# A change to a kernel

A Trainium2 kernel in raw Bass. Each change is traced through the code before it is run; then its result is given, and at the end why.

## The inputs

From the reference program:

~~~python
kernel_name = 'mk_recurrent_d2_jaxref_r4_2d5036'
~~~

The reference program's inputs, by name, type and shape:

~~~text
L0_attn_x: float32 [8, 1024, 256]
L0_attn_W: float32 [256, 768]
L0_ffn_gate_w: float32 [8, 256]
L0_ffn_wg: float32 [8, 256, 64]
L0_ffn_wu: float32 [8, 256, 64]
L0_ffn_wd: float32 [8, 64, 256]
L1_attn_W_qkv: float32 [256, 768]
L1_attn_W_out: float32 [256, 256]
L1_attn_b_out: float32 [256]
L1_ffn_attn_mask: bool [1024, 1024]
L1_ffn_Wg: float32 [256, 16]
L1_ffn_Wq: float32 [16, 256, 64]
L1_ffn_bq: float32 [16, 64]
L1_ffn_Wkv: float32 [16, 256, 128]
L1_ffn_bkv: float32 [16, 128]
L1_ffn_Wo: float32 [16, 64, 256]
L1_ffn_bo: float32 [256]
L1_ffn_ln_g: float32 [256]
L1_ffn_ln_b: float32 [256]
~~~

## The kernel

This version passes the check below. Parts that the changes do not touch are left out, as marked.

~~~python
from contextlib import ExitStack
import concourse.bass as bass
from concourse import mybir
F32 = mybir.dt.float32
F32R = mybir.dt.float32r
BF16 = mybir.dt.bfloat16
I32 = mybir.dt.int32
U32 = mybir.dt.uint32
ALU = mybir.AluOpType
ACT = mybir.ActivationFunctionType
AX_X = mybir.AxisListType.X
P = 128
# ... lines 13 to 20 left out
def program(nc, x, W, gate_w, wg, wu, wd, W_qkv, W_out, b_out, ln_g, ln_b, out):
    z = Names()
    z.B, z.L, z.D = x.shape
# ... lines 24 to 29 left out
    z.SLOTS = z.TILES + z.E
# ... lines 31 to 35 left out
    with ExitStack() as whole:
# ... lines 37 to 44 left out
        z.before = sb("before", [P, P], BF16)
# ... lines 46 to 84 left out
def mm3(nc, out, lhs, rhs, first, last, **kw):
    nc.tensor.matmul(out, lhs[0], rhs[0], start=first, stop=False, **kw)
    nc.tensor.matmul(out, lhs[0], rhs[1], start=False, stop=False, **kw)
    return nc.tensor.matmul(out, lhs[1], rhs[0], start=False, stop=last, **kw)
def first_layer(nc, z, W, gate_w, wg, wu, wd):
    KD, D, E, NK, NV = z.KD, z.D, z.E, z.NK, z.NV
    UT = 2
    UNITS = z.TILES // UT
    ROW = z.L // (UT * P)
    SLOTS = 2 * ROW
    CU = CT // UT
    X_SLOTS, TWO = 4, 2
    V_LAG = ROW + 2
# ... lines 98 to 100 left out
    with ExitStack() as ctx:
# ... lines 102 to 143 left out
        m2 = sb("m2", [P, 2, KD, D], F32R)
        kv2 = sb("kv2", [P, TWO, 2, KD, NV], F32R)
        zsum = sb("zsum", [P, SLOTS, UT])
        zinv = sb("zinv", [P, SLOTS, UT])
        zeros = z.res[:, z.TILES - 1]
        t_ps = ps("t1_ps", [P, KD, UT * P])
        q_ps = ps("q1_ps", [P, KD, UT * P])
        k_ps = ps("k1_ps", [P, UT, 512])
        m_ps = ps("m1_ps", [P, KD, D])
        ks_ps = ps("ks1_ps", [P, 512])
        v_ps = ps("v1_ps", [P, UT, 512])
        count_ps = k_ps[:, 0, NK:NK + (CT + 1) * E]
        g = sems("w_loaded gate_loaded moe_w_loaded blank consts gate_turned rounded split step zeroed zeros_stored "
                 "stats_done halves_met diff_squared var_found var_ready rstd_ready shift_ready xn_ready xn_rounded "
                 "xn_split t_ready t_rounded t_split k_ready k_exp k_capped k_full k_read k_rounded k_split k_added q_ready q_exp "
                 "q_capped q_full q_rounded q_split best_found ties_found ties_ranked lead_found picked counted "
                 "row_based row_masked row_found row_ready row_kept base_moved sums_done m_rounded m_split kv_ready "
                 "kv_rounded kv_split v_ready zsum_ready zinv_ready rows_ready")
        x_loaded = [ctx.enter_context(nc.semaphore(f"xa_loaded{i}")) for i in range(X_SLOTS)]
        scattered = [ctx.enter_context(nc.semaphore(f"scattered{i}")) for i in range(SLOTS)]
        block = ctx.enter_context(nc.Block())
        x_units = z.x.rearrange("b (n u p) d -> (b n) p u d", u=UT, p=P)
        def there(n, least=0):
            return not isinstance(n, int) or least <= n < UNITS
        at = lambda i, ahead: (i + ahead) % SLOTS
        def chunk_counted(n, i, r):
            if (i - COUNT_LAG) % CU == 0 and there(n - COUNT_LAG):
                c = r * (SLOTS // CU) + (i - COUNT_LAG) // CU
                return c, (i - COUNT_LAG) // CU % TWO
            return None
        def row_closed(n, i, r):
            if (i - 1) % ROW == 0 and there(n - ROW - 1):
                return r * TWO + (i - 1) // ROW - 1, ((i - 1) // ROW - 1) % TWO
            return None
        run = lambda eng, first, step, last: pipeline(eng, first, step, last, UNITS, SLOTS)
        FREE = UNITS + 2 - V_LAG
        assert FREE % 2 == 0 and FREE + V_LAG > UNITS - CU + COUNT_LAG
        by_turns = lambda n: isinstance(n, int) and n >= FREE
        v_bank = lambda n: k_ps if by_turns(n) and n % 2 else v_ps
        gate_ps = v_ps[:, 0, 0:KD * E].rearrange("p (k e) -> p k e", e=E)
        weights = ((z.wq[:], w_s[:, :, 0:D]), (z.wkg[:, :, :, 0:D], w_s[:, :, D:2 * D]), (z.wkg[:, :, :, D:NK], gate_ps),
                   (z.wv[:], w_s[:, :, 2 * D:3 * D]))
        SPLITS = len(weights)
        @block.sync
        def _(sp):
            def step(n, i, r):
                m = n + 5
                if there(m):
                    if there(m, X_SLOTS):
                        sp.wait_ge(g["xn_ready"], m - X_SLOTS + 1)
                    sp.dma_start(xa[:, at(i, 5) % X_SLOTS], x_units[m]).then_inc(x_loaded[at(i, 5) % X_SLOTS], 16)
                if isinstance(m, int) and m == 1:
                    sp.dma_start(w_s[:], W.rearrange("(k p) n -> p k n", p=P)).then_inc(g["w_loaded"], 16)
                    sp.dma_start(gate_s, gate_w).then_inc(g["gate_loaded"], 16)
                if isinstance(m, int) and m == 4:
                    for k in range(KD):
                        for half, src in ((0, wg), (1, wu)):
                            sp.dma_start(z.wgu[:, k, :, half * z.DE:(half + 1) * z.DE],
                                         src[:, k * P:(k + 1) * P, :].rearrange("e p d -> p e d")).then_inc(g["moe_w_loaded"], 16)
                    for half in range(2):
                        sp.dma_start(z.wdn[half * z.DE:(half + 1) * z.DE], wd.rearrange("e d h -> d e h")).then_inc(g["moe_w_loaded"], 16)
                    sp.wait_ge(g["zeroed"], 1)
                    for e in range(E):
                        sp.dma_start(z.sorted_dram.ap()[e * z.REGION:e * z.REGION + P, :], zeros).then_inc(g["zeros_stored"], 16)
            run(sp, -5, step, UNITS - 1)
            sp.wait_ge(g["moe_w_loaded"], 16 * (2 * KD + 2))
            sp.wait_ge(g["zeros_stored"], 16 * E)
        @block.tensor
        def _(pe):
            def turn(n, i):
                if there(n):
                    pe.wait_ge(g["xn_ready"], n + 1)
                    if there(n, 1):
                        pe.wait_ge(g["t_split"], n)
                    for k in range(KD):
                        for t in range(UT):
                            m = nc.tensor.transpose(t_ps[:, k, t * P:(t + 1) * P], xn[:, i, t, k * P:(k + 1) * P], z.ident[:])
                    m.then_inc(g["t_ready"], 1)
            def q(n, i, r):
                if there(n):
# ... lines 224 to 232 stand in the diff
                                    [xt2[:, i % TWO, a, k, :] for a in range(2)], j == 0 and k == 0, k == KD - 1, skip_group_check=True)
                    m.then_inc(g["q_ready"], 1)
            def keys(n, i, r):
                if there(n):
                    if there(n, 1):
                        pe.wait_ge(g["k_read"], n)
                    before = chunk_counted(n - 1, (i - 1) % SLOTS, r if i else r - 1)
                    if before:
                        pe.wait_ge(g["base_moved"], before[0] + 1)
                    for t in range(UT):
                        for k in range(KD):
                            m = mm3(nc, k_ps[:, t, 0:NK], [xt2[:, i % TWO, a, k, t * P:(t + 1) * P] for a in range(2)],
                                    [z.wkg[:, a, k, :] for a in range(2)], k == 0, k == KD - 1, skip_group_check=True)
                        if t == 0:
                            count(n, i, r)
                    m.then_inc(g["k_ready"], 1)
            def count(n, i, r):
                counted = chunk_counted(n, i, r)
                if counted:
                    c, s = counted
                    pe.wait_ge(g["picked"], c + 1)
                    flat = pick[:, s].rearrange("p t e -> p (t e)")
                    m = nc.tensor.matmul(count_ps[:, 0:CT * E], z.before[:], flat, start=not there(n), stop=False, skip_group_check=True)
                    for d in range(1, CT):
                        nc.tensor.matmul(count_ps[:, d * E:CT * E], z.ones_b[:], flat[:, 0:(CT - d) * E], start=False, stop=False,
                                         skip_group_check=True)
                    for t in range(CT):
                        m = nc.tensor.matmul(count_ps[:, CT * E:], z.ones_b[:], pick[:, s, t, :], start=False,
                                             stop=(t == CT - 1), skip_group_check=True)
                    m.then_inc(g["counted"], 1)
            def sums(n, i, r):
                if there(n):
                    pe.wait_ge(g["xn_split"], n + 1)
# ... lines 266 to 272 stand in the diff
                        for j in range(KD):
                            m = mm3(nc, m_ps[:, j, :], [xn2[:, i % TWO, a, t, j * P:(j + 1) * P] for a in range(2)], kk,
                                    st and j == 0, en, skip_group_check=True)
                    if last:
                        pe.wait_ge(g["k_added"], 2 * n + 2)
                        for j in range(KD):
                            m = nc.tensor.matmul(ks_ps[:, 2 * j:2 * j + 2], k_sum[:, i // ROW, j * P:(j + 1) * P], z.ones[:],
                                                 start=j == 0, stop=True, skip_group_check=True)
                    m.then_inc(g["sums_done"], 1)
            def kv(n, i, r):
                closed = row_closed(n, i, r)
# ... lines 284 to 294 stand in the diff
                if there(n):
                    if i % ROW == 0:
                        pe.wait_ge(g["kv_split"], r * TWO + i // ROW + 1)
                    pe.wait_ge(g["q_split"], n + 1)
                    if by_turns(n) and n > FREE:
                        if n == FREE + 1:
                            pe.wait_ge(g["k_read"], UNITS)
                            pe.wait_ge(g["base_moved"], UNITS // CU)
                        pe.wait_ge(g["rows_ready"], UT * (n - 1))
                    elif there(n, 1):
                        pe.wait_ge(g["rows_ready"], UT * n)
                    for t in range(UT):
                        for j in range(KD):
                            m = mm3(nc, v_bank(n)[:, t, 0:NV], [qt2[:, i, a, j, t * P:(t + 1) * P] for a in range(2)],
                                    [kv2[:, i // ROW, a, j, :] for a in range(2)], j == 0, j == KD - 1)
                    m.then_inc(g["v_ready"], 1)
            def step(n, i, r):
                turn(n + 1, at(i, 1))
                if isinstance(n, int) and n == 0:
                    pe.wait_ge(g["split"], SPLITS + 6)
                q(n, i, r)
                keys(n, i, r)
                if not there(n):
                    count(n, i, r)
                sums(n - 1, at(i, -1), r if i else r - 1)
                kv(n, i, r)
                values(n - V_LAG, at(i, -V_LAG), r if i >= V_LAG else r - 1)
            pe.wait_ge(g["consts"], 6)
            pe.wait_ge(g["gate_loaded"], 16)
            for k in range(KD):
                t = nc.tensor.transpose(gate_ps[:, k], gate_s[:, k * P:(k + 1) * P], z.ident[0:E, 0:E])
            t.then_inc(g["gate_turned"], 1)
            run(pe, -1, step, UNITS - 1 + V_LAG)
        @block.scalar
        def _(act):
            def norm_apply(n, i):
                if there(n):
                    act.wait_ge(g["shift_ready"], n + 1)
                    if there(n, SLOTS):
                        act.wait_ge(scattered[i], (n - i) * (16 * UT // SLOTS))
                    for t in range(UT):
                        m = nc.scalar.activation(xn[:, i, t, :], xa[:, i % X_SLOTS, t, :], ACT.Identity,
                                                 bias=shift[:, i % X_SLOTS, t:t + 1], scale=rstd[:, i % X_SLOTS, t:t + 1])
                    m.then_inc(g["xn_ready"], 1)
            def round_xn(n, i):
                if there(n):
                    act.wait_ge(g["xn_ready"], n + 1)
                    if there(n, TWO):
                        act.wait_ge(g["sums_done"], n - TWO + 1)
                    nc.scalar.activation(xn2[:, i % TWO, 0], xn[:, i], ACT.Copy).then_inc(g["xn_rounded"], 1)
            def round_turned(n, i):
                if there(n):
                    act.wait_ge(g["t_ready"], n + 1)
                    nc.scalar.activation(xt2[:, i % TWO, 0], t_ps[:], ACT.Copy).then_inc(g["t_rounded"], 1)
            def exp_q(n, i):
                if there(n):
                    act.wait_ge(g["q_ready"], n + 1)
                    if there(n, TWO):
                        act.wait_ge(g["q_split"], n - TWO + 1)
                    nc.scalar.activation(qf[:, i % TWO], q_ps[:], ACT.Exp).then_inc(g["q_exp"], 1)
            def exp_keys(n, i):
                if there(n):
                    act.wait_ge(g["k_ready"], n + 1)
                    if there(n, TWO):
                        act.wait_ge(g["k_split"], n - TWO + 1)
                    nc.scalar.activation(kf[:, i % TWO], k_ps[:, :, 0:D], ACT.Exp).then_inc(g["k_exp"], 1)
            def round_q(n, i):
                if there(n):
                    act.wait_ge(g["q_full"], n + 1)
                    nc.scalar.activation(qt2[:, i, 0], qf[:, i % TWO], ACT.Copy).then_inc(g["q_rounded"], 1)
            def round_keys(n, i):
                if there(n):
                    act.wait_ge(g["k_full"], n + 1)
                    if there(n, TWO):
                        act.wait_ge(g["sums_done"], n - TWO + 1)
                    nc.scalar.activation(k2[:, i % TWO, 0], kf[:, i % TWO], ACT.Copy).then_inc(g["k_rounded"], 1)
            def round_sums(n, i, r):
                closed = row_closed(n, i, r)
                if closed:
                    act.wait_ge(g["sums_done"], n - 1)
                    nc.scalar.activation(m2[:, 0], m_ps[:], ACT.Copy).then_inc(g["m_rounded"], 1)
                    nc.scalar.activation(kv2[:, closed[1], 0, :, D:NV], ks_ps[:, 0:2 * KD].rearrange("p (j c) -> p j c", c=2),
                                         ACT.Copy).then_inc(g["m_rounded"], 1)
            def round_kv(n, i, r):
# ... lines 379 to 385 stand in the diff
                    if isinstance(n, int) and n == UNITS - 1:
                        act.wait_ge(g["zeros_stored"], 16 * E)
                    for t in range(UT):
                        nc.scalar.activation(z.res[:, bass.ds(UT * n + t, 1), :], v_bank(n)[:, t, 0:D].unsqueeze(1), ACT.Copy,
                                             scale=zinv[:, i, t:t + 1]).then_inc(g["rows_ready"], 1)
            def step(n, i, r):
                round_sums(n, i, r)
                round_turned(n + 1, at(i, 1))
                scale_rows(n - V_LAG - 1, at(i, -V_LAG - 1))
                exp_q(n, i)
                norm_apply(n + 2, at(i, 2))
                exp_keys(n, i)
                round_q(n, i)
                round_xn(n, i)
                round_keys(n, i)
                round_kv(n, i, r)
            act.wait_ge(g["w_loaded"], 16)
            for dst, src in weights:
                if src is gate_ps:
                    act.wait_ge(g["gate_turned"], 1)
                nc.scalar.activation(dst[:, 0], src, ACT.Copy).then_inc(g["rounded"], 1)
            run(act, -2, step, UNITS + V_LAG)
        @block.vector
        def _(dve):
            def norm_stats(n, i):
                if there(n):
                    s = i % X_SLOTS
                    dve.wait_ge(x_loaded[s], (n - s) * (16 // X_SLOTS) + 16)
                    for t in range(UT):
                        nc.vector.bn_stats(stats[:, s, t], xa[:, s, t, :]).then_inc(g["stats_done"], 1)
            def meet_halves(n, i):
                if there(n):
                    s = i % X_SLOTS
                    dve.wait_ge(g["stats_done"], UT * n + UT)
                    nc.vector.tensor_tensor(pair[:, s], stats[:, s, :, 1:3], stats[:, s, :, 4:6], ALU.add).then_inc(g["halves_met"], 1)
                    nc.vector.tensor_tensor(diff[:, s], stats[:, s, :, 1], stats[:, s, :, 4], ALU.subtract).then_inc(g["halves_met"], 1)
            def square_difference(n, i):
                if there(n):
                    s = i % X_SLOTS
                    dve.wait_ge(g["halves_met"], 2 * n + 2)
                    nc.vector.scalar_tensor_tensor(diff_sq[:, s], diff[:, s], 0.25, diff[:, s], ALU.mult, ALU.mult).then_inc(g["diff_squared"], 1)
                    nc.vector.tensor_scalar(neg_mean[:, s], pair[:, s, :, 0], -0.5, None, ALU.mult)
            def variance(n, i):
                if there(n):
                    s = i % X_SLOTS
                    dve.wait_ge(g["diff_squared"], n + 1)
                    nc.vector.scalar_tensor_tensor(var[:, s], pair[:, s, :, 1], 1.0 / D, diff_sq[:, s], ALU.mult, ALU.add).then_inc(g["var_found"], 1)
            def variance_eps(n, i):
                if there(n):
                    s = i % X_SLOTS
                    dve.wait_ge(g["var_found"], n + 1)
                    nc.vector.tensor_scalar(var_eps[:, s], var[:, s], LN_EPS, None, ALU.add).then_inc(g["var_ready"], 1)
            def split_turned(n, i):
                if there(n):
                    dve.wait_ge(g["t_rounded"], n + 1)
                    nc.vector.tensor_tensor(xt2[:, i % TWO, 1], t_ps[:], xt2[:, i % TWO, 0].bitcast(F32), ALU.subtract).then_inc(g["t_split"], 1)
            def cap_q(n, i):
                if there(n):
                    f = qf[:, i % TWO]
                    dve.wait_ge(g["q_exp"], n + 1)
                    nc.vector.tensor_scalar(f, f, 1.0, None, ALU.min).then_inc(g["q_capped"], 1)
            def fill_q(n, i):
                if there(n):
                    f = qf[:, i % TWO]
                    dve.wait_ge(g["q_capped"], n + 1)
                    nc.vector.scalar_tensor_tensor(f, q_ps[:], 0.0, f, ALU.max, ALU.add).then_inc(g["q_full"], 1)
            def cap_keys(n, i):
                if there(n):
                    f = kf[:, i % TWO]
                    dve.wait_ge(g["k_exp"], n + 1)
                    nc.vector.tensor_scalar(f, f, 1.0, None, ALU.min).then_inc(g["k_capped"], 1)
            def fill_keys(n, i):
                if there(n):
                    f = kf[:, i % TWO]
                    dve.wait_ge(g["k_capped"], n + 1)
                    nc.vector.scalar_tensor_tensor(f, k_ps[:, :, 0:D], 0.0, f, ALU.max, ALU.add).then_inc(g["k_full"], 1)
                    nc.vector.tensor_copy(logit[:, i // CU % TWO, i % CU * UT:i % CU * UT + UT, :], k_ps[:, :, D:NK]).then_inc(g["k_read"], 1)
            def add_keys(n, i, t):
                if there(n):
                    rows = k_sum[:, i // ROW]
                    if t == 0:
                        dve.wait_ge(g["k_full"], n + 1)
                    if i % ROW == 0:
                        if t == 0:
                            if there(n, SLOTS):
                                dve.wait_ge(g["sums_done"], n - ROW)
                            nc.vector.tensor_tensor(rows, kf[:, i % TWO, 0], kf[:, i % TWO, 1], ALU.add).then_inc(g["k_added"], 2)
                    else:
                        dve.wait_ge(g["k_added"], 2 * n + t)
                        nc.vector.tensor_tensor(rows, rows, kf[:, i % TWO, t], ALU.add).then_inc(g["k_added"], 1)
            def split_keys(n, i):
                if there(n):
                    dve.wait_ge(g["k_rounded"], n + 1)
                    nc.vector.tensor_tensor(k2[:, i % TWO, 1], kf[:, i % TWO], k2[:, i % TWO, 0].bitcast(F32), ALU.subtract).then_inc(g["k_split"], 1)
            def route_and_place(n, i, r):
                routed = (r * (SLOTS // CU) + i // CU + 1, i // CU % TWO) if there(n) and i % CU == CU - 1 else None
                counted = chunk_counted(n, i, r)
                if counted:
                    c, s = counted
                    dve.wait_ge(g["counted"], c + 1)
                    if not (isinstance(c, int) and c == 0):
                        dve.wait_ge(g["base_moved"], c)
                    nc.vector.tensor_tensor(row[:, s], count_ps[:, 0:CT * E].rearrange("p (t e) -> p t e", e=E),
                                            z.next_row[:].unsqueeze(1).to_broadcast([P, CT, E]), ALU.add).then_inc(g["row_based"], 1)
                if routed:
                    rc, rs = routed
                    dve.wait_ge(g["k_read"], n + 1)
                    nc.vector.tensor_reduce(best[:, rs], logit[:, rs], AX_X, ALU.max).then_inc(g["best_found"], 1)
                if counted:
                    dve.wait_ge(g["row_based"], c + 1)
                    nc.vector.tensor_tensor(z.next_row[:], count_ps[:, CT * E:], z.next_row[:], ALU.add).then_inc(g["base_moved"], 1)
                    nc.vector.tensor_tensor(row[:, s], row[:, s], pick[:, s], ALU.mult).then_inc(g["row_masked"], 1)
                if routed:
                    dve.wait_ge(g["best_found"], rc)
                    nc.vector.tensor_tensor(tied[:, rs], logit[:, rs], best[:, rs].unsqueeze(2).to_broadcast([P, CT, E]), ALU.is_equal).then_inc(g["ties_found"], 1)
                if counted:
                    dve.wait_ge(g["row_masked"], c + 1)
                    nc.vector.tensor_reduce(row_f[:, s], row[:, s], AX_X, ALU.add).then_inc(g["row_found"], 1)
                if routed:
                    dve.wait_ge(g["ties_found"], rc)
                    nc.vector.tensor_tensor(tied[:, rs], tied[:, rs], z.first_rank[:], ALU.mult).then_inc(g["ties_ranked"], 1)
                if counted:
                    dve.wait_ge(g["row_found"], c + 1)
                    nc.vector.tensor_copy(row_u[:, (i - COUNT_LAG) // CU % (SLOTS // CU)], row_f[:, s]).then_inc(g["row_ready"], 1)
                if routed:
                    dve.wait_ge(g["ties_ranked"], rc)
                    nc.vector.tensor_reduce(lead[:, rs], tied[:, rs], AX_X, ALU.max).then_inc(g["lead_found"], 1)
                if counted:
                    nc.vector.tensor_copy(z.place[:, bass.ds(CT * c, CT)], row_f[:, s]).then_inc(g["row_kept"], 1)
                if routed:
                    dve.wait_ge(g["lead_found"], rc)
                    nc.vector.tensor_tensor(pick[:, rs], tied[:, rs], lead[:, rs].unsqueeze(2).to_broadcast([P, CT, E]), ALU.is_equal).then_inc(g["picked"], 1)
            def keep_pick(n, i, r):
                if there(n) and i % CU == CU - 1:
                    rc = r * (SLOTS // CU) + i // CU + 1
                    dve.wait_ge(g["picked"], rc)
                    nc.vector.tensor_copy(z.chosen[:, bass.ds(CT * rc - CT, CT), :], pick[:, i // CU % TWO])
            def split_sums(n, i, r):
                closed = row_closed(n, i, r)
                if closed:
                    b, s = closed
                    dve.wait_ge(g["m_rounded"], 2 * b + 2)
                    nc.vector.tensor_tensor(m2[:, 1], m_ps[:], m2[:, 0].bitcast(F32), ALU.subtract).then_inc(g["m_split"], 1)
                    nc.vector.tensor_tensor(kv2[:, s, 1, :, D:NV], ks_ps[:, 0:2 * KD].rearrange("p (j c) -> p j c", c=2),
                                            kv2[:, s, 0, :, D:NV].bitcast(F32), ALU.subtract).then_inc(g["m_split"], 1)
            def split_kv(n, i, r):
                closed = row_closed(n, i, r)
# ... lines 533 to 539 stand in the diff
                    nc.vector.tensor_scalar(zsum[:, i], v_bank(n)[:, :, D], Z_EPS, 2.0, ALU.add, ALU.mult).then_inc(g["zsum_ready"], 1)
            def invert_divisors(n, i):
                if there(n):
                    dve.wait_ge(g["zsum_ready"], n + 1)
                    nc.vector.reciprocal(zinv[:, i], zsum[:, i]).then_inc(g["zinv_ready"], 1)
            def split_weights():
                for k, (dst, src) in enumerate(weights):
                    dve.wait_ge(g["rounded"], k + 1)
                    nc.vector.tensor_tensor(dst[:, 1], src, dst[:, 0].bitcast(F32), ALU.subtract).then_inc(g["split"], 1)
                dve.wait_ge(g["consts"], 6)
                for dst, src in ((z.ones, ones_s[:, 0:2]), (z.ones_b, ones_s), (z.before, tri_s), (z.causal, causal_s),
                                 (z.ident_b, z.ident[:]), (z.slot_id, ids[:])):
                    nc.vector.tensor_copy(dst[:], src).then_inc(g["split"], 1)
            links = 0
            def link(ins):
                nonlocal links
                links += 1
                ins.then_inc(g["step"], 1)
                dve.wait_ge(g["step"], links)
            shape = [P, z.SLOTS, E]
            of_slots = lambda v: v[:].unsqueeze(2).to_broadcast(shape)
            of_experts = lambda v: v[:].unsqueeze(1).to_broadcast(shape)
            spare = w_s[:].rearrange("p k n -> p (k n)")
            past = spare[:, 0:z.SLOTS * E].rearrange("p (s e) -> p s e", e=E)
            def table_experts():
                dve.wait_ge(g["base_moved"], UNITS // CU)
                link(nc.vector.tensor_tensor(held[:], z.next_row[:], z.region0[:], ALU.subtract))
                link(nc.vector.tensor_scalar(held[:], held[:], float(P - 1), None, ALU.add))
                link(nc.vector.tensor_copy(held_i[:], held[:]))
                link(nc.vector.tensor_scalar(tiles_i[:], held_i[:], P.bit_length() - 1, None, ALU.arith_shift_right))
                link(nc.vector.tensor_copy(tiles[:], tiles_i[:]))
                link(nc.vector.memset(one_col[:], 1.0))
                link(nc.vector.tensor_tensor_scan(ends[:], one_col[:], tiles[:], 0.0, ALU.mult, ALU.add))
                link(nc.vector.scalar_tensor_tensor(z.moved[:], ends[:], float(-P), z.next_row[:], ALU.mult, ALU.add))
            def table_owners():
                link(nc.vector.memset(change[:, E - 1:E], 0.0))
                link(nc.vector.tensor_tensor(change[:, 0:E - 1], z.moved[:, 1:E], z.moved[:, 0:E - 1], ALU.subtract))
                link(nc.vector.tensor_tensor(past, of_experts(ends), of_slots(z.slot_id), ALU.is_le))
                link(nc.vector.tensor_reduce(owner[:], past, AX_X, ALU.add))
            def table_offsets():
                link(nc.vector.tensor_tensor(past, past, of_experts(change), ALU.mult))
                link(nc.vector.tensor_reduce(offset[:], past, AX_X, ALU.add))
            def table_rows():
                link(nc.vector.tensor_scalar(real[:], owner[:], float(E), None, ALU.is_lt))
                link(nc.vector.tensor_scalar(offset[:], offset[:], z.moved[:, 0:1], None, ALU.add))
                link(nc.vector.scalar_tensor_tensor(first_row[:], z.slot_id[:], float(P), offset[:], ALU.mult, ALU.add))
                link(nc.vector.tensor_tensor(first_row[:], first_row[:], real[:], ALU.mult))
                link(nc.vector.tensor_copy(z.row_i[:], first_row[:]))
                link(nc.vector.tensor_scalar(owner[:], owner[:], float(E - 1), None, ALU.min))
                link(nc.vector.tensor_copy(z.owners_i[:], owner[:]))
            tables = {UNITS + 2: table_owners, UNITS + 3: table_offsets, UNITS + 4: table_rows}
            def step(n, i, r):
                late, ahead = (n - V_LAG - 1, at(i, -V_LAG - 1)), (n + 3, at(i, 3))
                if isinstance(n, int) and n == -1:
                    split_weights()
                base_divisors(*late)
                add_keys(n - 1, at(i, -1), 0)
                split_keys(n - 1, at(i, -1))
                add_keys(n - 1, at(i, -1), 1)
                invert_divisors(*late)
                split_sums(n, i, r)
                split_turned(n + 1, at(i, 1))
                norm_stats(*ahead)
                cap_q(n, i)
                meet_halves(*ahead)
                fill_q(n, i)
                square_difference(*ahead)
                cap_keys(n, i)
                variance(*ahead)
                fill_keys(n, i)
                variance_eps(*ahead)
                route_and_place(n, i, r)
                if isinstance(n, int) and n == UNITS + 1:
                    table_experts()
                split_kv(n, i, r)
                keep_pick(n, i, r)
                if isinstance(n, int) and n in tables:
                    tables[n]()
            run(dve, -3, step, UNITS + V_LAG)
            dve.wait_ge(g["row_kept"], UNITS // CU)
        @block.gpsimd
        def _(pool):
            def norm_scale(n, i):
                if there(n):
                    s = i % X_SLOTS
                    pool.wait_ge(g["var_ready"], n + 1)
                    nc.gpsimd.tensor_tensor(rstd[:, s], var_eps[:, s], z.neg_half[:, 0:UT], ALU.pow).then_inc(g["rstd_ready"], 1)
                    pool.wait_ge(g["rstd_ready"], n + 1)
                    nc.gpsimd.tensor_tensor(shift[:, s], neg_mean[:, s], rstd[:, s], ALU.mult).then_inc(g["shift_ready"], 1)
            def split_xn(n, i):
                if there(n):
                    pool.wait_ge(g["xn_rounded"], n + 1)
                    s = i % TWO
                    nc.gpsimd.tensor_tensor(xn2[:, s, 1], xn[:, i], xn2[:, s, 0].bitcast(F32), ALU.subtract).then_inc(g["xn_split"], 1)
            def split_q(n, i):
                if there(n):
                    pool.wait_ge(g["q_rounded"], n + 1)
                    nc.gpsimd.tensor_tensor(qt2[:, i, 1], qf[:, i % TWO], qt2[:, i, 0].bitcast(F32), ALU.subtract).then_inc(g["q_split"], 1)
            def placed(n, i, r):
                if there(n):
                    pool.wait_ge(g["row_ready"], r * (SLOTS // CU) + i // CU + 1)
            def scatter(n, i):
                if there(n):
                    for t in range(UT):
                        k = i % CU * UT + t
                        nc.gpsimd.indirect_dma_start(
                            out=z.sorted_dram.ap(), out_offset=bass.IndirectOffsetOnAxis(ap=row_u[:, i // CU, k:k + 1], axis=0),
                            in_=xn[:, i, t, :], in_offset=None).then_inc(scattered[i], 16)
            def step(n, i, r):
                norm_scale(n + 2, at(i, 2))
                placed(n - SCATTER_LAG, at(i, -SCATTER_LAG), r if i >= SCATTER_LAG else r - 1)
                split_q(n - 1, at(i, -1))
                scatter(n - SCATTER_LAG, at(i, -SCATTER_LAG))
                split_xn(n, i)
            nc.gpsimd.memset(z.ident[:], 0.0).then_inc(g["blank"], 1)
            nc.gpsimd.memset(tri_s, 1.0).then_inc(g["blank"], 1)
            nc.gpsimd.memset(causal_s, 0.0).then_inc(g["blank"], 1)
            pool.wait_ge(g["blank"], 3)
            nc.gpsimd.affine_select(out=z.ident[:], in_=z.ident[:], compare_op=ALU.not_equal, fill=1.0, base=0,
                                    pattern=[[-1, P]], channel_multiplier=1).then_inc(g["consts"], 1)
            nc.gpsimd.affine_select(out=tri_s, in_=tri_s, compare_op=ALU.is_gt, fill=0.0, base=0,
                                    pattern=[[1, P]], channel_multiplier=-1).then_inc(g["consts"], 1)
            nc.gpsimd.affine_select(out=causal_s, in_=causal_s, compare_op=ALU.is_ge, fill=MASKED, base=0,
                                    pattern=[[-1, P]], channel_multiplier=1).then_inc(g["consts"], 1)
            nc.gpsimd.memset(ones_s, 1.0).then_inc(g["consts"], 1)
            nc.gpsimd.iota(ids[:], pattern=[[1, z.SLOTS]], base=0, channel_multiplier=0).then_inc(g["consts"], 1)
            nc.gpsimd.memset(z.neg_half[:], -0.5)
            for e in range(E):
                nc.gpsimd.memset(z.first_rank[:, :, e:e + 1], float(E - e))
                nc.gpsimd.memset(z.region0[:, e:e + 1], float(e * z.REGION + P))
                nc.gpsimd.memset(z.next_row[:, e:e + 1], float(e * z.REGION + P))
            nc.gpsimd.memset(z.place[:, z.TILES:], 0.0).then_inc(g["consts"], 1)
            nc.gpsimd.memset(zeros, 0.0).then_inc(g["zeroed"], 1)
            pool.wait_ge(g["consts"], 6)
            run(pool, -2, step, UNITS - 1 + SCATTER_LAG)
            for i in range(SLOTS):
                pool.wait_ge(scattered[i], 16 * UT * UNITS // SLOTS)
def experts(nc, z, W_qkv, W_out, b_out, ln_g, ln_b):
    KD, D, E, DE, SLOTS = z.KD, z.D, z.E, z.DE, z.SLOTS
    QUAD = 4
    PAIRS = SLOTS // 2
    ROUNDS = PAIRS // QUAD
    assert PAIRS == ROUNDS * QUAD
    with ExitStack() as ctx:
        sb, ps, sems = scope(nc, ctx)
        shift_all = sb("shift_all", [P, z.TILES, E])
        shift = sb("shift", [P, z.TILES])
        xg = sb("xg", [P, QUAD, 2, D])
        xgt = sb("xgt", [P, QUAD, KD, 2, P])
        gate = sb("gate", [P, 2, 2, DE])
        hid = sb("hid", [P, 2, 2, 2, DE])
        hidt = sb("hidt", [P, 2, 2, P], F32R)
        wdn2 = sb("wdn2", [P, 2, E, D], F32R)
        th = sb("th", [P, 2, 2, D])
        y = sb("y", [P, QUAD, 2, D])
# ... lines 695 to 834 left out
        def _(act):
            def copy_turned(n, i, reused):
# ... lines 837 to 839 left out
                nc.scalar.activation(xgt[:, i], t_ps[:, i % 2], ACT.Copy).then_inc(g["t_copied"], 1)
# ... lines 841 to 844 left out
            def copy_hidden(n, i):
                act.wait_ge(g["ht_ready"], n + 1)
                nc.scalar.activation(hidt[:, i % 2], ht_ps[:, i % 2, 0:2 * P].rearrange("p (u t) -> p u t", u=2), ACT.Copy).then_inc(g["ht_rounded"], 1)
# ... lines 848 to 879 left out
        def _(dve):
# ... lines 881 to 888 left out
            def hidden_rest(n, i):
                dve.wait_ge(g["ht_rounded"], n + 1)
                nc.vector.tensor_tensor(hidt[DE:P, i % 2], ht_ps[DE:P, i % 2, 0:2 * P].rearrange("p (u t) -> p u t", u=2),
                                        hidt[DE:P, i % 2], ALU.subtract).then_inc(g["ht_copied"], 1)
# ... lines 893 to 917 left out
            nc.vector.tensor_tensor(wdn2[:, 1], z.wdn[:], wdn2[:, 0], ALU.subtract).then_inc(g["wdn_split"], 1)
# ... lines 919 to 923 left out
            nc.vector.tensor_tensor(z.place[:, 0:z.TILES], z.place[:, 0:z.TILES], shift[:], ALU.subtract).then_inc(g["shift_found"], 1)
# ... lines 925 to 929 left out
def second_layer(nc, z):
    B, KD, D = z.B, z.KD, z.D
# ... lines 932 to 935 left out
    SLOTS = 4
    assert UNITS % SLOTS == 0 and UT * D <= 512
    with ExitStack() as ctx:
# ... lines 939 to 972 left out
        q_ps = ps("q_ps", [P, KD, UT * P])
# ... lines 974 to 988 left out
        def there(n, least=0):
            return not isinstance(n, int) or least <= n < UNITS
        run = lambda eng, first, step, last: pipeline(eng, first, step, last, UNITS, SLOTS)
        at = lambda i, ahead: (i + ahead) % SLOTS
        turns = lambda n, i, k: (n - i) * (k // SLOTS)
        @block.sync
        def _(sp):
# ... lines 996 to 1004 left out
            def step(n, i, _):
                load(n + 4, i)
                store(n - 2, at(i, -2))
# ... lines 1008 to 1011 left out
        def _(pe):
            def q(n, i):
                if there(n):
# ... lines 1015 to 1017 left out
                    for j in range(KD):
                        for k in range(KD):
                            m = nc.tensor.matmul(q_ps[:, j, :], wqk[:, k, j * P:(j + 1) * P], xt[:, i % 2, k, :],
# ... lines 1021 to 1067 left out
            def step(n, i, _):
                q(n, i)
                turn(n + 1, at(i, 1))
                v(n, i)
                turn_probs(n - 1, at(i, -1))
                scores(n, i)
                attend(n - 1, at(i, -1))
            for o, src in ((t_ps, z.w2[:, :, 0:D]), (q_ps, z.w2[:, :, D:2 * D]), (v_ps, z.w2[:, :, 2 * D:3 * D]), (a_ps, z.wo[:, :, :])):
# ... lines 1076 to 1089 left out
        def _(act):
            def copy_q(n, i):
                if there(n):
                    act.wait_ge(g["q_ready"], n + 1)
                    nc.scalar.activation(qt[:, i % 2], q_ps[:], ACT.Copy).then_inc(g["q_copied"], 1)
            def copy_turned(n, i):
                if there(n):
# ... lines 1097 to 1099 left out
                    nc.scalar.activation(xt[:, i % 2], t_ps[:], ACT.Copy).then_inc(g["t_copied"], 1)
            def copy_probs(n, i):
                if there(n):
# ... lines 1103 to 1105 left out
                    nc.scalar.activation(prt[:, i % 2], pt_ps[:, 0:UT], ACT.Copy).then_inc(g["pt_copied"], 1)
            def copy_v(n, i):
                if there(n):
# ... lines 1109 to 1111 left out
                    nc.scalar.activation(vo[:, i % 2], v_ps[:], ACT.Copy).then_inc(g["v_copied"], 1)
# ... lines 1113 to 1131 left out
            def step(n, i, _):
                copy_q(n, i)
                exp(n - 1, at(i, -1))
                copy_turned(n + 1, at(i, 1))
                copy_probs(n - 1, at(i, -1))
                copy_v(n, i)
                norm_apply(n + 2, at(i, 2))
                tanh(n, i)
            for f, o in enumerate((t_ps, q_ps, v_ps, a_ps)):
                act.wait_ge(g["turned_ready"], f + 1)
                nc.scalar.activation(turned[:, f], o[:], ACT.Copy).then_inc(g["turned_copied"], 1)
            for f, (dst, o) in enumerate(((wqk, t_ps), (wvo, v_ps))):
                act.wait_ge(g["folded_ready"], f + 1)
                nc.scalar.activation(dst[:], o[:], ACT.Copy, scale=-SCALE if dst is wqk else 1.0).then_inc(g["folded_copied"], 1)
            run(act, -2, step, UNITS)
        @block.vector
        def _(dve):
# ... lines 1149 to 1163 left out
            def norm_stats(n, i):
                if there(n):
                    dve.wait_ge(g["x1_ready"], n + 1)
                    if there(n + 2, SLOTS):
                        index(n + 2, at(i, 2))
                    for t in range(UT):
                        nc.vector.bn_stats(stats[:, i, t], z.res[:, bass.ds(UT * n + t, 1), :]).then_inc(g["stats_done"], 1)
            def meet_halves(n, i):
                if there(n):
                    dve.wait_ge(g["stats_done"], UT * n + UT)
                    nc.vector.tensor_tensor(pair[:, i], stats[:, i, :, 1:3], stats[:, i, :, 4:6], ALU.add).then_inc(g["halves_met"], 1)
                    nc.vector.tensor_tensor(diff[:, i], stats[:, i, :, 1], stats[:, i, :, 4], ALU.subtract).then_inc(g["halves_met"], 1)
# ... lines 1176 to 1232 left out
            def step(n, i, _):
                back, next_one, ahead = (n - 1, at(i, -1)), (n + 2, at(i, 2)), (n + 3, at(i, 3))
# ... lines 1235 to 1242 left out
                scale_gate(n + 1, at(i, 1))
# ... lines 1244 to 1259 left out
        def _(pool):
# ... lines 1261 to 1285 left out
            def step(n, i, _):
                gather(n + 4, i)
                norm_scale(n + 2, at(i, 2))
                shift_gate(n, i)
                indexed(n + 5, at(i, 5))
                result(n - 2, at(i, -2))
# ... lines 1292 to 1310 left out
~~~

## The check

Each version is built for the chip and then run in the instruction-level simulator with its race detector on. The run must end, and the outputs must be finite and agree with the reference within bounds. A version can fail by a data race, a semaphore race, a deadlock, NaN or inf, wrong values, a read of memory that it has not written, or a refusal by the build. The simulator fills memory that was never written with NaN and refuses most reads of bytes that still belong to an earlier tile.

## Change 1, to the kernel above

~~~diff
--- before.py
+++ after.py
@@ -224,9 +224,6 @@
                     pe.wait_ge(g["t_split"], n + 1)
                     if there(n, 1):
                         pe.wait_ge(g["q_full"], n)
-                    closed = row_closed(n - 1, (i - 1) % SLOTS, r if i else r - 1)
-                    if closed:
-                        pe.wait_ge(g["kv_split"], closed[0] + 1)
                     for j in range(KD):
                         for k in range(KD):
                             m = mm3(nc, q_ps[:, j, :], [z.wq[:, a, k, j * P:(j + 1) * P] for a in range(2)],
@@ -266,7 +263,7 @@
                     pe.wait_ge(g["k_split"], n + 1)
                     first, last = i % ROW == 0, i % ROW == ROW - 1
                     if first and there(n, 1):
-                        pe.wait_ge(g["m_split"], (r * TWO + i // ROW) * 2)
+                        pe.wait_ge(g["kv_split"], r * TWO + i // ROW)
                     for t in range(UT):
                         st, en = first and t == 0, last and t == UT - 1
                         kk = [k2[:, i % TWO, a, t, :] for a in range(2)]
@@ -284,11 +281,9 @@
                 if closed:
                     b, _ = closed
                     pe.wait_ge(g["m_split"], 2 * b + 2)
-                    if there(n):
-                        pe.wait_ge(g["q_full"], n + 1)
                     for j in range(KD):
                         for k in range(KD):
-                            m = mm3(nc, q_ps[:, j, :], [m2[:, a, k, j * P:(j + 1) * P] for a in range(2)],
+                            m = mm3(nc, m_ps[:, j, :], [m2[:, a, k, j * P:(j + 1) * P] for a in range(2)],
                                     [z.wv[:, a, k, :] for a in range(2)], j == 0 and k == 0, k == KD - 1, skip_group_check=True)
                     m.then_inc(g["kv_ready"], 1)
             def values(n, i, r):
@@ -379,7 +374,7 @@
                 closed = row_closed(n, i, r)
                 if closed:
                     act.wait_ge(g["kv_ready"], closed[0] + 1)
-                    nc.scalar.activation(kv2[:, closed[1], 0, :, 0:D], q_ps[:], ACT.Copy).then_inc(g["kv_rounded"], 1)
+                    nc.scalar.activation(kv2[:, closed[1], 0, :, 0:D], m_ps[:], ACT.Copy).then_inc(g["kv_rounded"], 1)
             def scale_rows(n, i):
                 if there(n):
                     act.wait_ge(g["zinv_ready"], n + 1)
@@ -533,7 +528,7 @@
                 if closed:
                     b, s = closed
                     dve.wait_ge(g["kv_rounded"], b + 1)
-                    nc.vector.tensor_tensor(kv2[:, s, 1, :, 0:D], q_ps[:], kv2[:, s, 0, :, 0:D].bitcast(F32), ALU.subtract).then_inc(g["kv_split"], 1)
+                    nc.vector.tensor_tensor(kv2[:, s, 1, :, 0:D], m_ps[:], kv2[:, s, 0, :, 0:D].bitcast(F32), ALU.subtract).then_inc(g["kv_split"], 1)
             def base_divisors(n, i):
                 if there(n):
                     dve.wait_ge(g["v_ready"], n + 1)
~~~

### Trace

1. The hunks, in the diff's order.
 - `q`: drops the wait on `kv_split` for a row closed in the previous step; touches `q_ps` and `kv_split`.
 - `sums`: the first unit of a row waited on `m_split` at `(r * TWO + i // ROW) * 2`; it now waits on `kv_split` at `r * TWO + i // ROW`. Touches `m_ps`.
 - `kv`: drops the wait on `q_full`, and its product goes to `m_ps[:, j, :]` instead of `q_ps[:, j, :]`.
 - `round_kv`: ScalarE reads `m_ps` instead of `q_ps`.
 - `split_kv`: VectorE reads `m_ps` instead of `q_ps`.
 No tile, tag or semaphore is added.

2. Operands. `m_ps` is `ps("m1_ps", [P, KD, D])`. The `kv` product has `m2[:, a, k, j * P:(j + 1) * P]` as stationary operand and `z.wv[:, a, k, :]` as moving operand, and the wv source is `w_s[:, :, 2 * D:3 * D]`, so the output per j is [P, D]. That is exactly `m_ps[:, j, :]`. The destinations `kv2[:, s, 0, :, 0:D]` and `kv2[:, s, 1, :, 0:D]` are [P, KD, D], which matches `m_ps[:]`. The VectorE instruction has one tensor from PSUM and one from SBUF, which the Trainium skill's PSUM page allows. The operands are legal.

3. Hunk 1, the `q` wait. Suspicion: could `q(n)` overwrite a product still being read? After the change no printed line of `kv`, `round_kv` or `split_kv` names `q_ps`. The remaining readers of `q_ps` are `exp_q` and `fill_q`. `fill_q` waits for `q_capped`, which follows `q_exp`, so `q_full` >= n shows that both reads of unit n-1 are finished. The retained `pe.wait_ge(g["q_full"], n)` closes this one.

4. Index facts for the row boundary. `SLOTS = 2 * ROW`. `row_closed(n, i, r)` is true when `(i - 1) % ROW == 0` and `there(n - ROW - 1)`. The first such n is ROW + 1. For ROW = 4: SLOTS = 8, n = 5, i = 5, r = 0, and the result is b = 0 * 2 + 4 // 4 - 1 = 0, s = 0. So row 0 is closed at step n = 5, that is ROW + 1. For ROW = 1: n = 2, i = 0, r = 1, and b = 2 + (-1) - 1 = 0; the same n = ROW + 1.

5. TensorE's order inside one step, quoted: `q(n, i, r)`, `keys(n, i, r)`, `sums(n - 1, at(i, -1), r if i else r - 1)`, `kv(n, i, r)`, `values(...)`. In step ROW + 1 the `sums` call is for unit ROW, which is the first unit of row 1, and it comes in front of `kv(ROW + 1)`, which closes row 0.

6. The passing version at this point, for ROW = 4. `sums(4)` has i = 4, `first` true, and waited for `m_split` >= (0 + 1) * 2 = 2. `split_sums(5)` on VectorE makes those two increments after `m_rounded` >= 2, which `round_sums(5)` on ScalarE makes after `sums_done` >= 4. Units 0 to 3 have given `sums_done` = 4 by step 4. None of that depends on what TensorE issues after `sums(4)`, so the old wait could be met.

7. The changed version at the same point. `sums(4)` waits for `xn_split` >= 5 and `k_split` >= 5, then for `kv_split` >= r * TWO + i // ROW = 0 + 1 = 1. Question: who can raise `kv_split` to 1 while TensorE stands there?
 - The printed increment is in `split_kv`: `.then_inc(g["kv_split"], 1)`, after `dve.wait_ge(g["kv_rounded"], b + 1)`, so for b = 0 it needs `kv_rounded` >= 1.
 - `kv_rounded` is raised in `round_kv` after `act.wait_ge(g["kv_ready"], closed[0] + 1)`, so it needs `kv_ready` >= 1.
 - `kv_ready` is raised by `m.then_inc(g["kv_ready"], 1)` at the end of `kv`, first reached in `kv(5)`.
 - `kv(5)` stands behind `sums(4)` in TensorE's own program, in the same step.
 The wait therefore needs an increment that TensorE itself makes only after passing the wait. No earlier step supplies it: at n = 1 `there(1 - 5)` is false, and at n = 2, 3, 4 `(i - 1) % 4` is 1, 2, 3.

8. Could TensorE run past the wait? It is a wait in its instruction stream. The Trainium skill's TensorE page allows only weight loads to be pulled ahead of matmuls in flight, while matmuls keep program order, so the matmuls of `kv(5)` and their increment do not overtake the wait.

9. Does the case occur at all? `there(n, 1)` skips the wait only for unit 0. A second row is needed. `z.B` comes from `x.shape`, and the call that passes `x` is in left-out lines, but the kernel makes two row slots (`TWO`), loops over trips of `SLOTS` = two rows with a symbolic n, and step 6's wait served row changes. With symbolic n, `there` returns true, so the wait is emitted in loop trips as well. For r = 1, i = 0 the level would be 2, and the matching `kv` (b = 1) again is one call later in the same step. Every row change has the same shape.

10. The other engines at the stop. ScalarE in step 5 can do `round_sums(5)`, then continues until `round_kv(5)`, waiting for `kv_ready` >= 1. VectorE stops at the latest at `split_kv(5)` on `kv_rounded` >= 1. Neither raises `kv_split`. The queue of the gpsimd engine has no increment of it either. The cycle is TensorE on VectorE on ScalarE on TensorE.

11. The remaining places: accesses to `m_ps` before the stop. In step 5, `round_sums` and `split_sums` read `m_ps` after `sums_done` >= 4, while TensorE's next writes to that buffer are behind the unmet wait. So no unordered access or bank conflict on `m_ps` arises first. The dropped `q_full` wait in `kv` guarded `q_ps` only, and `kv`'s retained `m_split` >= 2 * b + 2 covers the reads of the old sums by the two `split_sums` subtractions.

12. A second consequence, reached only if the wait were somehow met: `kv` would write `m_ps` with its first matmul starting at `j == 0 and k == 0` after `sums(4)` had begun row 1's accumulation in the same buffer, destroying it. That would be wrong values, but it stands behind the stop.

13. Weighing. The circular wait of step 7 is certain on every schedule and is met at the first row change, in front of any harm from the shared accumulator. The shapes and the `q_ps` reuse close cleanly. The forecast is a deadlock: TensorE waits at the first unit of row 1 for `kv_split`, which needs the `kv` product that TensorE issues next.

Verdict before the run: it deadlocks (chance of passing: 3 in 100).

### Result

The version deadlocked.

~~~text
DeadlockException: Deadlock detected!
simulate(): machine quiescent with 47 timeline(s) still parked — deadlock:
  core 0 I-2091: parked on SemWait { wait: SyncWait { sync_type: semaphore, id: 153, ant_name: Some("kv_ready"), wait_mode: sem_ge_imm, wait_value: Some(1), wait_reg: None }, receive_overhead_ns: 8 }
  core 0 I-3009: parked on SemWait { wait: SyncWait { sync_type: semaphore, id: 154, ant_name: Some("kv_rounded"), wait_mode: sem_ge_imm, wait_value: Some(1), wait_reg: None }, receive_overhead_ns: 7 }
  core 0 I-4227: parked on SemWait { wait: SyncWait { sync_type: semaphore, id: 119, ant_name: Some("xn_rounded"), wait_mode: sem_ge_imm, wait_value: Some(7), wait_reg: None }, receive_overhead_ns: 35 }
  core 0 I-467: parked on SemWait { wait: SyncWait { sync_type: semaphore, id: 155, ant_name: Some("kv_split"), wait_mode: sem_ge_imm, wait_value: Some(1), wait_reg: None }, receive_overhead_ns: 29 }
[cut]
~~~

## Trying a fix

Step 7 found this: I-467 is the first-unit wait in `sums` for `kv_split` 1, I-3009 waits for `kv_rounded` 1, I-2091 for `kv_ready` 1. The message is cut. TensorE must issue `kv` before `sums`, which also mends step 12's overwrite.

~~~diff
--- before.py
+++ after.py
@@ -312,6 +312,6 @@
                 if not there(n):
                     count(n, i, r)
+                kv(n, i, r)
                 sums(n - 1, at(i, -1), r if i else r - 1)
-                kv(n, i, r)
                 values(n - V_LAG, at(i, -V_LAG), r if i >= V_LAG else r - 1)
             pe.wait_ge(g["consts"], 6)
~~~

`kv` at a row change needs `m_split`, which rests on `sums` from the previous TensorE step, so it can run first. Its product is read by `round_kv` and `split_kv` before `kv_split` admits the next row's sums. The waits of ScalarE and VectorE before those reads ask only for earlier `sums_done` counts and for `keys` and `count`, already issued. The remaining risk is a cycle through left-out lags or `pipeline`; it looks small. Chance of passing: 92 in 100.

The patched version passed the check.

The pass confirms that issuing `kv` first breaks the circle and keeps the shared `m_ps`; the patched version was not run on a chip. It gives up overlap: at a row change TensorE's `sums` and `values` stand behind `split_kv`, late in VectorE's step. The forecast's "ask only for" is too narrow: those engines also wait on `t_ready`, `v_ready` and `act.wait_ge(g["q_ready"], n + 1)`, all from work that TensorE issued earlier.

## Why change 1 failed

A wait cannot be met if its increment rests on work that the same engine issues behind it. The rule comes from the code's program order; the Trainium skill's page on debugging hangs names unsatisfiable semaphore waits as a cause, so a chip would hang too (not run). Before the change, `sums` waited for `m_split`, which needs the finished row's sums and nothing that TensorE issues behind that wait, and `kv` wrote `q_ps`.

The trace in hindsight. The forecast was right, and by the real cause. Step 7 decided it, and it holds.

The assumed ROW = 4 rested on the shape of `x`; only the call that passes `x` is in left-out lines. The message likely bears it out: ScalarE reaches `round_kv` in step ROW + 1 after ROW + 2 increments of `xn_rounded`, and the parked wait for 7 fits six. Step 9's doubt about a second row is settled by the parked `kv_split` wait at 1 while `kv_ready` is still below 1: the other wait at that level, in `values` for unit 0, stands behind the `kv` that raises `kv_ready`.

Step 12's second fault, `kv` overwriting the new row's sums in `m_ps`, was never reached. The patched version does not have it, because `kv` precedes those sums and their wait for `kv_split` follows both reads of the product.

To carry over. When a wait is moved to a later link of a chain, check that the waiting engine's program issues, before the wait, all of its own work on which that link rests.
